# A change to a kernel

A Trainium2 kernel in raw Bass. Each change is traced through the code before it is run; then its result is given, and at the end why.

## The kernel

This version passes the check below. Parts that the changes do not touch are left out, as marked.

~~~python
from contextlib import ExitStack
import concourse.bass as bass
from concourse import mybir
F32 = mybir.dt.float32
F16 = mybir.dt.float16
BF16 = mybir.dt.bfloat16
I32 = mybir.dt.int32
ALU = mybir.AluOpType
ACT = mybir.ActivationFunctionType
AX = mybir.AxisListType
P = 128
BATCHES = 16
D = 256
# ... lines 14 to 19 left out
class Unit:
    def __init__(self, i, per, off, total, before=0, first=0):
        self.i, self.per, self.off, self.total = i, per, off, total
        self.before, self.first = before, first
        self.lane = off % per
    def lag(self, n):
        return Unit(self.i, self.per, self.off - n, self.total, self.before, self.first)
    def of(self, size):
        return Unit(self.i, self.per // size, self.off // size, self.total // size, self.before // size,
                    self.first)
    def count(self, each, extra=0):
        more = (self.before + self.off) * each + extra
        if isinstance(self.i, int):
            return self.i * self.per * each + more
        return Count(self.i * (self.per * each) + more, self.first * self.per * each + more)
# ... lines 35 to 40 left out
def wait(eng, sem, value):
    if isinstance(value, Count):
        assert value.least > 0, (sem, value.least)
        eng.wait_ge(sem, value.value)
    elif value > 0:
        eng.wait_ge(sem, value)
def wait_alone(core, eng, *signals):
    assert all(value.least > 0 for _, value in signals if isinstance(value, Count)), signals
    signals = [(sem, eng.to_reg(value.value) if isinstance(value, Count) else value) for sem, value in signals]
    if any(not isinstance(value, int) for _, value in signals):
        eng.wait_ge(core.consts_ready, 1)
    for sem, value in signals:
        if not isinstance(value, int) or value > 0:
            eng.wait_ge(sem, value)
def units(eng, total, per, lag, body, before=0, peeled=None):
# ... lines 56 to 63 left out
class Core:
# ... lines 65 to 71 left out
    def sb(self, name, shape, dt=F32):
        return self.ctx.enter_context(self.nc.sbuf_tensor(name, shape, dt))
    def local(self, name, shape, dt=F32):
        rows, *free = shape
        size = 1
        for n in free:
            size *= n
        words = -(-size * {F32: 4, I32: 4, F16: 2, BF16: 2}[dt] // 4)
        at, self.used = self.used, self.used + words
        assert self.used <= ARENA, (name, self.used)
        got = self.arena[0:rows, at:at + words]
        if dt != F32:
            got = got.bitcast(dt)
        names = " ".join(f"d{k}" for k in range(len(free)))
        if len(free) > 1:
            got = got.rearrange(f"p ({names}) -> p {names}", **{f"d{k}": n for k, n in enumerate(free)})
        return got
    def new_part(self):
        self.used = 0
    def sem(self, name):
        return self.ctx.enter_context(self.nc.semaphore(name))
    def bank(self, n, dt=F32):
        b = self.psum[:, n, :]
        return b if dt == F32 else b.bitcast(dt)
def end_part(core, n):
    def barrier(eng):
        eng.drain().then_inc(core.part_done, 1)
        eng.wait_ge(core.part_done, 5 * (n + 1))
    return barrier
def constants(core):
    c = core
    c.ident = c.sb("ident", [P, P])
    c.ident_b = c.sb("ident_b", [P, P], BF16)
    c.same_head = c.sb("same_head", [P, P])
# ... lines 106 to 135 stand in the diff
def part_a(core, x_in, ctx_in):
    c, nc = core, core.nc
# ... lines 138 to 141 left out
    TOTAL = BATCHES * PAIRS
    STATS, RSTD, ROWS, SQUARE, SUM, CTX, CLIP, LENGTH = 3, 4, 5, 7, 8, 9, 9, 10
    LOAD, CTX_OUT, UNIT, HIGH, LOW, STORE, GATHER = 1, 11, 11, 12, 13, 14, 16
# ... lines 145 to 152 stand in the diff
    stats = c.local("stats_a", [P, 2, 6])
    mv = c.local("mv_a", [P, 2, 2])
# ... lines 155 to 168 left out
    loaded = [c.sem(f"a_loaded{n}") for n in range(4)]
    stacked = [c.sem(f"a_stacked{n}") for n in range(2)]
    stored = [c.sem(f"a_stored{n}") for n in range(2)]
    res_loaded = [c.sem(f"a_res{n}") for n in range(2)]
    ctx_kept = [c.sem(f"a_ctx_kept{n}") for n in range(2)]
    kept = [c.sem(f"a_kept{n}") for n in range(2)]
    S = {n: c.sem("a_" + n) for n in (
        "var", "rstd", "y", "sq", "lengths", "clipped", "rlen",
        "unit", "high", "low", "vt", "v_evicted", "ctx_high", "ctx_low",
        "scores", "exps", "values", "out", "comb", "ratio", "ones")}
# ... lines 179 to 234 left out
    def pool(eng):
        eng.memset(v_t[:, :, :, :, :], 1.0).then_inc(S["ones"], 1)
        def body(u):
            b = batch_at(u, COMBINE)
            if b:
                p = b.lane % 2
                wait(eng, S["comb"], b.count(6, 6))
                wait(eng, kept[p], b.of(2).count(16))
                eng.tensor_tensor(x_out[:, p, :], comb[:, 3, :], comb[:, 5, :], ALU.mult).then_inc(S["ratio"], 1)
                wait(eng, S["ratio"], b.count(1, 1))
                wait(eng, res_loaded[p], b.of(2).count(16, 16))
                eng.tensor_tensor(x_out[:, p, :], x_out[:, p, :], x_res[:, p, :], ALU.add).then_inc(S["out"], 1)
        units(eng, TOTAL, 16, LAST + 1, body, peeled=PEELED)
# ... lines 248 to 293 left out
    def vector(eng):
        def body(u):
# ... lines 296 to 321 left out
            if b:
# ... lines 323 to 329 left out
                to = v_t[:, n, :, :, :].rearrange("p k (h s) d -> p k h s d", s=2)
# ... lines 331 to 336 left out
                eng.tensor_scalar(length[:, b.lane % 2, :], LEN_BANK, TINY, None, ALU.max).then_inc(S["clipped"], 1)
# ... lines 338 to 360 left out
    def tensor(eng):
        eng.wait_ge(c.consts_ready, 1)
        def body(u):
# ... lines 364 to 392 left out
            if v.live:
# ... lines 394 to 398 left out
                wait(eng, S["exps"], v.count(1, 1))
# ... lines 400 to 408 left out
class Ternary:
    def __init__(self, core, name, dram, k):
# ... lines 411 to 413 left out
        self.t = core.sb("t_" + name, [P, self.chunks, self.blocks * P], BF16)
        self.mean = None
def prepare_ternary(core, drams):
# ... lines 417 to 423 stand in the diff
    for m in M:
        m.mean = c.w_mean[:, m.k:m.k + 1]
# ... lines 426 to 436 stand in the diff
            eng.dma_start(r[:, 0:whole, :], m.dram[0:whole * P, :].rearrange("(b p) n -> p b n", p=P))\
               .then_inc(loaded[m.k], 16)
            if whole < m.blocks:
                eng.dma_start(r[0:m.outs - whole * P, whole, :], m.dram[whole * P:, :]).then_inc(loaded[m.k], 16)
# ... lines 441 to 447 stand in the diff
            eng.tensor_scalar(r[:, :, :], r[:, :, :], per[:, m.k:m.k + 1], ROUND, ALU.mult, ALU.add)\
               .then_inc(S["scaled"], 1)
    def vector(eng):
        for m, r in zip(M, raw):
            if m.outs % P:
                eng.memset(r[m.outs % P:, m.blocks - 1, :], 0.0).then_inc(S["padded"], 1)
        eng.wait_ge(S["padded"], sum(m.outs % P > 0 for m in M))
        for m, r in zip(M, raw):
            arrived(eng, m)
            eng.tensor_reduce(colsum[:, m.k:m.k + 1], r[:, :, :], AX.XY, ALU.add, apply_absolute_value=True)\
               .then_inc(S["sums"], 1)
        eng.wait_ge(S["total"], 1)
        for m in M:
            eng.tensor_scalar(m.mean, c.bank(7)[:, m.k:m.k + 1], 1.0 / (m.outs * m.ins), 1e-5, ALU.mult, ALU.max)\
               .then_inc(S["mean"], 1)
        for m in M:
            eng.wait_ge(S["mean"], m.k + 1)
            eng.reciprocal(per[:, m.k:m.k + 1], m.mean).then_inc(S["per"], 1)
        for m, r in zip(M, raw):
            eng.wait_ge(S["scaled"], m.k + 1)
            eng.tensor_scalar(r[:, :, :], r[:, :, :], ROUND - 1.0, ROUND + 1.0, ALU.max, ALU.min)\
               .then_inc(S["clipped"], 1)
        for n, (m, k, blocks) in enumerate(GROUPS):
            w = min(P, m.ins - k * P)
            eng.wait_ge(S["turned"], n + 1)
            eng.tensor_copy(m.t[0:w, k, blocks[0] * P:(blocks[-1] + 1) * P],
                            c.bank(n % BANKS, BF16)[0:w, 0:len(blocks) * P]).then_inc(S["evicted"], 1)
    def scalar(eng):
        for m, r, t in zip(M, raw, q):
# ... lines 477 to 487 stand in the diff
            if n >= BANKS:
                eng.wait_ge(S["evicted"], n - BANKS + 1)
            for j, blk in enumerate(blocks):
                t = eng.transpose(c.bank(n % BANKS, BF16)[0:w, P * j:P * j + P], q[m.k][:, blk, k * P:k * P + w],
                                  c.ident_b[:, :])
            t.then_inc(S["turned"], 1)
    return sync, pool, scalar, vector, tensor
def ffn_signals(c):
    S = {n: c.sem(f"ffn_{n}") for n in (
        "var", "rstd", "y", "gelu", "act", "out", "turned1", "turned2", "evicted1", "evicted2",
        "wide", "narrow")}
    for k in (1, 2):
        for s in ("ss", "mx", "ms", "inv", "am", "mul", "dq", "shift", "q"):
            S[s, k] = c.sem(f"ffn_{s}{k}")
    return (S, *([c.sem(f"ffn_{n}{p}") for p in range(2)] for n in ("loaded", "res_loaded", "kept")))
def part_ffn(core, name, up, gate, down, x_dram):
# ... lines 504 to 507 left out
    ROWS, SHIFT, WIDE_AT, ACTIVATE, INNER, DOWN, LAST = 1, 2, 3, 4, 5, 6, 7
# ... lines 509 to 519 left out
    q_t = {1: c.local("q1t_" + name, [P, 2, 2, P], BF16), 2: c.local("q2t_" + name, [P, 2, CHUNKS2, P], BF16)}
# ... lines 521 to 529 left out
        before = 0
    else:
        before = BATCHES
    S, loaded, res_loaded, kept = c.ffn_signals
    small_of = lambda s, k, p: small[s, k][:, p, :]
    HALF = WIDE // 2
    t1_bank = lambda p: c.bank(p, BF16)[:, 0:D]
# ... lines 537 to 544 left out
    def sync(eng):
        def body(u):
            p = u.lane
            if u.live:
                wait_alone(c, eng, (S["y"], u.count(1, -1)))
                eng.dma_start(x_b[:, p:p + 1, :], c.x_rows[:, bass.ds(u.number, 1), :]).then_inc(loaded[p], 16)
            v = u.lag(LAST - 2)
            if v.live:
                wait_alone(c, eng, (S["out"], v.count(1, -1)))
                eng.dma_start(x_res[:, v.lane:v.lane + 1, :], c.x_rows[:, bass.ds(v.number, 1), :])\
                   .then_inc(res_loaded[v.lane], 16)
            v = u.lag(LAST)
            if v.live:
                wait(eng, S["out"], v.count(1, 1))
                if x_dram is None:
                    eng.dma_start(c.x_rows[:, bass.ds(v.number, 1), :], x_out[:, v.lane:v.lane + 1, :])\
                       .then_inc(kept[v.lane], 16)
                else:
                    eng.dma_start(x_dram[bass.ds(v.number, 1), :, :].rearrange("a p n -> p (a n)"),
                                  x_out[:, v.lane, :]).then_inc(kept[v.lane], 16)
        units(eng, BATCHES, 2, LAST, body, before, peeled=PEELED)
        for p in range(2):
            eng.wait_ge(kept[p], 16 * ((before + BATCHES) // 2))
# ... lines 568 to 578 left out
    def pool(eng):
        def body(u):
            v = u.lag(ROWS)
            if v.live:
                wait(eng, S["var"], v.count(3, 3))
                wait(eng, S["y"], v.count(1, -1))
                eng.tensor_tensor(rstd[:, v.lane, :], var[:, v.lane, :], c.minus_half[:, 0:1], ALU.pow)\
                   .then_inc(S["rstd"], 1)
            if u.lag(SHIFT).live:
                power(eng, 1, u.lag(SHIFT))
            if u.lag(INNER).live:
                power(eng, 2, u.lag(INNER))
            if u.lag(SHIFT).live:
                shift(eng, 1, u.lag(SHIFT))
            if u.lag(INNER).live:
                shift(eng, 2, u.lag(INNER))
        units(eng, BATCHES, 2, LAST, body, before, peeled=PEELED)
    def scalar(eng):
# ... lines 597 to 606 left out
        def body(u):
# ... lines 608 to 610 left out
            if v.live:
                wait(eng, S["turned2"], v.count(1, 1))
                wait(eng, S["narrow"], v.count(1, -1))
                turned = T2_BANK[:, 0:CHUNKS2 * P].rearrange("p (k r) -> p k r", k=CHUNKS2)
# ... lines 615 to 621 left out
            if v.live:
                p = v.lane
                wait(eng, S["wide"], v.count(1, 1))
                if gate is None:
                    wait(eng, S["dq", 1], v.count(1, 1))
                    eng.activation(act1[:, p, :].rearrange("p (a n) -> p a n", a=2), up_banks(p), ACT.Gelu,
                                   scale=small_of("dq", 1, p)).then_inc(S["gelu"], 1)
# ... lines 629 to 632 left out
                else:
                    wait(eng, S["dq", 1], v.count(1, 1))
                    wait(eng, S["act"], v.count(1, -1))
                    eng.activation(act1[:, p, :].rearrange("p (a n) -> p a n", a=2), gate_banks(p), ACT.Silu,
                                   scale=dq_gate[:, p, :]).then_inc(S["gelu"], 1)
            if u.lag(ROWS).live:
                squares(1, u.lag(ROWS))
        units(eng, BATCHES, 2, LAST, body, before, peeled=PEELED)
    def vector(eng):
# ... lines 642 to 650 left out
        def top(k, v):
            p = v.lane
            wait(eng, S["inv", k], v.count(1, 1))
            wait(eng, S["mx", k], v.count(1, 1))
            eng.tensor_scalar(small_of("am", k, p), small_of("mx", k, p), small_of("inv", k, p), 1e-5,
                              ALU.mult, ALU.max).then_inc(S["am", k], 1)
        def over_top(k, v):
            wait(eng, S["am", k], v.count(2, 1))
            eng.reciprocal(small_of("ram", k, v.lane), small_of("am", k, v.lane)).then_inc(S["am", k], 1)
        def factor(k, v):
            p = v.lane
            wait(eng, S["am", k], v.count(2, 2))
            wait(eng, S["shift", k], v.count(1, -1))
            eng.tensor_scalar(small_of("mul", k, p), small_of("inv", k, p), small_of("ram", k, p), 127.0,
                              ALU.mult, ALU.mult).then_inc(S["mul", k], 1)
# ... lines 666 to 674 left out
        def quantise(k, v):
            p = v.lane
            wait(eng, S["shift", k], v.count(1, 1))
            if k == 1:
                wait(eng, S["turned1"], v.count(1, -1))
            else:
                wait(eng, S["turned2"], v.count(1, -1))
            eng.tensor_scalar(q[k][:, p, :], shifted[k][:, p, :], ROUND, 127.0, ALU.subtract, ALU.min)\
               .then_inc(S["q", k], 1)
# ... lines 684 to 688 left out
        def body(u):
            v = u.lag(LAST)
            if v.live:
# ... lines 692 to 694 left out
                wait(eng, res_loaded[p], v.of(2).count(16, 16))
                wait(eng, kept[p], v.of(2).count(16))
# ... lines 697 to 712 stand in the diff
                wait(eng, S["shift", 1], v.count(1, -1))
# ... lines 714 to 732 stand in the diff
                wait(eng, S["dq", 1], v.count(1, 1))
                wait(eng, S["shift", 2], v.count(1, -1))
# ... lines 735 to 745 stand in the diff
                wait(eng, S["var"], u.count(3))
                eng.bn_stats(stats[:, p, :], x_b[:, p, :]).then_inc(S["var"], 1)
            if inner_.live:
                worth(2, inner_, down)
# ... lines 750 to 760 left out
        units(eng, BATCHES, 2, LAST, body, before, peeled=PEELED)
    def tensor(eng):
        def body(u):
            w_ = u.lag(WIDE_AT)
# ... lines 765 to 789 left out
            if w_.live:
# ... lines 791 to 793 left out
                if gate is not None:
                    wait(eng, S["act"], w_.count(1))
# ... lines 796 to 802 left out
                mm.then_inc(S["wide"], 1)
        units(eng, BATCHES, 2, LAST, body, before, peeled=PEELED)
    return sync, pool, scalar, vector, tensor
HEADS, KV_HEADS, HEAD_DIM = 16, 4, 128
SHARE = HEADS // KV_HEADS
HALF = HEAD_DIM // 2
W_SCALE = 64.0
def prepare_attention(core, wq, wk, wv, wo, q_norm, k_norm, pos_ctx, pos_x, inv_freq):
    c = core
    c.wq_t = c.sb("wq_t", [P, 2, 2, HEADS * HEAD_DIM], F16)
    c.wkv_t = c.sb("wkv_t", [P, 2, 2, KV_HEADS, 2, HEAD_DIM], F16)
    c.wo_t = c.sb("wo_t", [P, 2, HEADS, D], F16)
# ... lines 815 to 823 stand in the diff
    pos_t = c.local("pos_t", [P, 2 * BATCHES])
    freq = c.local("freq", [P, HALF])
# ... lines 826 to 828 left out
    loaded = {n: c.sem("p_loaded_" + n) for n in ("wq", "wk", "wo", "rows", "pos")}
    S = {n: c.sem("p_" + n) for n in ("turned", "high", "low", "rows", "posf", "post", "postc", "freq", "trig",
                                      "norms", "angle", "abs")}
    BANKS = 4
    GROUPS = []
    for k in range(2):
        for a in range(0, HEADS, 4):
            GROUPS.append(("wq", [wq_raw[:, a + j, P * k:P * k + P] for j in range(4)],
                           [c.wq_t[:, s, k, P * a:P * a + 4 * P] for s in range(2)]))
        for kv in range(2):
            GROUPS.append(("wk", [wkv_raw[:, 4 * kv + j, P * k:P * k + P] for j in range(4)],
                           [c.wkv_t[:, s, k, :, kv, :] for s in range(2)]))
    for r in range(2):
        for a in range(0, HEADS, 4):
# ... lines 843 to 868 stand in the diff
        eng.wait_ge(S["abs"], 1)
        for kind in range(2):
# ... lines 871 to 877 stand in the diff
        eng.tensor_copy(pos_t[:, :], c.bank(6)[:, 0:2 * BATCHES]).then_inc(S["postc"], 1)
        eng.wait_ge(S["rows"], 1)
        wide = c.bank(5)[:, 0:2 * HEAD_DIM + HALF]
        eng.tensor_copy(freq[:, :], wide[:, 2 * HEAD_DIM:]).then_inc(S["freq"], 1)
        eng.tensor_scalar(c.norm_cos[:, 0, :], wide[:, 0:HEAD_DIM], HEAD_DIM**-0.5, None, ALU.mult)\
           .then_inc(S["trig"], 1)
        eng.tensor_copy(c.norm_cos[:, 1, :], wide[:, HEAD_DIM:2 * HEAD_DIM]).then_inc(S["trig"], 1)
        eng.wait_ge(S["trig"], 2)
        eng.tensor_copy(c.norm_sin[:, :, 0:HALF], c.norm_cos[:, :, 0:HALF]).then_inc(S["trig"], 1)
        eng.tensor_scalar(c.norm_sin[:, :, HALF:], c.norm_cos[:, :, HALF:], -1.0, None, ALU.mult)\
           .then_inc(S["trig"], 1)
        eng.wait_ge(S["postc"], 1)
        eng.wait_ge(S["freq"], 1)
        J = 2 * BATCHES
        eng.tensor_tensor(angle, pos_t[:, :].unsqueeze(2).broadcast_to([P, J, HALF]),
                          freq[:, :].unsqueeze(1).broadcast_to([P, J, HALF]), ALU.mult).then_inc(S["angle"], 1)
# ... lines 894 to 897 left out
        high, middle = 6.28125, 0.00193023681640625
        low = 6.283185307179586 - high - middle
        for n, part in enumerate((high, middle, low)):
            eng.wait_ge(S["angle"], 3 + n)
# ... lines 902 to 911 stand in the diff
           .then_inc(S["post"], 1)
# ... lines 913 to 918 stand in the diff
                eng.wait_ge(S["low"], n - BANKS + 1)
# ... lines 920 to 926 stand in the diff
    TOTAL = BATCHES * GROUPS
    PER = 8
    KEYS = 2 * P
    PROJ, ROPE, TURN, SCORE, EXPS, VALUE, OUT = 3, 4, 5, 5, 6, 7, 8
# ... lines 931 to 935 left out
    ctx_t = c.local("ctxt_c", [P, 2, 2, 2, P], F16)
# ... lines 937 to 947 left out
    sums = c.local("sums_c", [P, 6])
# ... lines 949 to 959 left out
    q_t = c.local("qt_c", [P, 2, 2, SHARE * P], F16)
    k_t = c.local("kt_c", [P, 2, 2, KEYS], F16)
    top = c.local("top_c", [P, 2, SHARE])
    bias = c.local("bias_c", [P, 2, SHARE])
    total = c.local("total_c", [P, 2, SHARE])
    share = c.local("share_c", [P, 2, SHARE])
# ... lines 966 to 974 left out
    S = {n: c.sem("c_" + n) for n in (
        "var", "rstd", "y", "yt", "yt_high", "yt_low", "tables",
        "q", "kv", "ms", "r", "q_cos", "q_rot", "k_raw", "k_n", "k_rot",
        "v_high", "v_low", "qt", "kt", "qt_high", "qt_low", "kt_high", "kt_low",
        "scores", "bias", "exps", "share", "probs", "pt_a", "pt_b", "pt_a_high", "pt_a_low",
        "pt_b_high", "pt_b_low", "attn", "at_high", "at_low", "o", "out")}
# ... lines 981 to 983 left out
    def sync(eng):
# ... lines 985 to 1008 left out
        units(eng, TOTAL, PER, LAST, body, peeled=2)
        for p in range(2):
            eng.wait_ge(kept[p], 16 * (BATCHES // 2))
    def pool(eng):
        def body(u):
            b = u.of(GROUPS)
            p = b.lane
            if u.lane % GROUPS == 1 and u.live:
                wait(eng, S["var"], b.count(3, 3))
                wait(eng, S["y"], b.count(1))
# ... lines 1019 to 1033 stand in the diff
                    eng.tensor_tensor(to[:, :, :, :], k_n[:, :, :, :], table["k"][:, wb.lane, :, :, :], ALU.mult)\
                       .then_inc(S["k_rot"], 1)
                wait(eng, S["kt"], w.count(1, -1))
                wait(eng, S["k_rot"], w.count(4, 2))
# ... lines 1038 to 1047 stand in the diff
            if u.lane % GROUPS != 0 and u.live:
                wait(eng, loaded[p], b.of(2).count(48, 48))
# ... lines 1050 to 1052 left out
                for trig, to, norm in ((0, turn_cos, c.norm_cos), (1, turn_sin, c.norm_sin)):
# ... lines 1054 to 1057 left out
                if u.lane % GROUPS == GROUPS - 1:
                    last.then_inc(S["tables"], 1)
        units(eng, TOTAL, PER, LAST, body)
    def scalar(eng):
        eng.preload_act_table_set("natural_log_exp_and_others")
        def exps(w, heads):
            if not w.live:
                return
            t = w.lane % 2
            wait(eng, S["bias"], w.count(2, 2))
            wait(eng, S["pt_b"], w.count(1, -1))
            wait(eng, S["share"], w.count(1, -1))
            for h in heads:
                eng.activation(probs[:, t, h, :], S_BANKS[:, h, :], ACT.Exp, bias=bias[:, t, h:h + 1],
                               scale=r[:, w.lane % 4, h:h + 1], accum_out=total[:, t, h:h + 1])\
                   .then_inc(S["exps"], 1)
        def body(u):
            w = u.lag(OUT)
            if w.live:
# ... lines 1077 to 1089 stand in the diff
                b = u.of(GROUPS)
                wait(eng, S["yt"], b.count(1, 1))
                wait(eng, S["q"], b.count(GROUPS, -GROUPS))
                eng.activation(y_t[:, b.lane, 0, :, :].rearrange("p k r -> p (k r)"), TB[:, KEYS:2 * KEYS], ACT.Copy)\
                   .then_inc(S["yt_high"], 1)
            w = u.lag(ROPE)
            if w.live:
                wait(eng, S["r"], w.count(1, 1))
                wait(eng, S["k_rot"], w.count(4))
                for n in range(2):
                    eng.activation(k_n[:, n, :, :].rearrange("p s f -> p (s f)"),
                                   k_raw[:, w.lane % 2, n, :, :].rearrange("p s f -> p (s f)"), ACT.Copy,
                                   scale=r[:, w.lane % 4, SHARE + n:SHARE + n + 1]).then_inc(S["k_n"], 1)
            w = u.lag(PROJ)
            if w.live:
# ... lines 1105 to 1121 stand in the diff
    def vector(eng):
        def body(u):
            w = u.lag(LAST)
            if w.lane % GROUPS == GROUPS - 1 and w.live:
                b = w.of(GROUPS)
                p = b.lane
                wait(eng, S["o"], b.count(GROUPS, GROUPS))
                wait(eng, res_loaded[p], b.of(2).count(16, 16))
                wait(eng, kept[p], b.of(2).count(16))
# ... lines 1131 to 1133 left out
            if w.live:
                t, wb = w.lane % 2, w.of(GROUPS)
                wait(eng, S["tables"], wb.count(1, 1))
# ... lines 1137 to 1162 left out
            if w.live:
                t = w.lane % 2
                wait(eng, S["kt_high"], w.count(1, 1))
                if u.lane % GROUPS == 2 and u.live:
                    wait(eng, S["yt_high"], u.of(GROUPS).count(1, 1))
                eng.tensor_tensor(k_t[:, t, 1, :], TB[:, 0:KEYS], k_t[:, t, 0, :], ALU.subtract).then_inc(S["kt_low"], 1)
            if u.lane % GROUPS == 2 and u.live:
                b = u.of(GROUPS)
                wait(eng, S["yt_high"], b.count(1, 1))
                high = y_t[:, b.lane, 0, :, :].rearrange("p k r -> p (k r)")
# ... lines 1173 to 1183 left out
            w = u.lag(PROJ)
            if w.live:
                wait(eng, S["v_high"], w.count(1, 1))
# ... lines 1187 to 1192 stand in the diff
                                 k_raw[:, w.lane % 2, n, :, :].rearrange("p s f -> p (s f)")).then_inc(S["ms"], 1)
            w = u.lag(EXPS)
            if w.live:
                t = w.lane % 2
                wait(eng, S["exps"], w.count(SHARE, SHARE))
                wait(eng, S["probs"], w.count(SHARE, -SHARE))
                eng.reciprocal(share[:, t, :], total[:, t, :]).then_inc(S["share"], 1)
# ... lines 1200 to 1220 left out
            w = u.lag(PROJ)
            if w.live:
# ... lines 1223 to 1230 stand in the diff
                                  ALU.mult, ALU.add).then_inc(S["ms"], 1)
            w = u.lag(SCORE)
            if w.live:
# ... lines 1234 to 1239 stand in the diff
                eng.scalar_tensor_tensor(bias[:, t, :], top[:, t, :], -1.0, r[:, w.lane % 4, 0:SHARE], ALU.mult, ALU.mult)\
                   .then_inc(S["bias"], 1)
        units(eng, TOTAL, PER, LAST, body, peeled=3)
    PASSES = ((0, 0), (0, 1), (1, 0))
    def tensor(eng):
        def body(u):
            w = u.lag(TURN)
            if w.live:
                t = w.lane % 2
                wait(eng, S["q_rot"], w.count(2, 2))
                wait(eng, S["pt_a_low"], w.count(1, -(VALUE - TURN)))
# ... lines 1251 to 1255 left out
            if u.lane % GROUPS == 2 and u.live:
                b = u.of(GROUPS)
                wait(eng, S["y"], b.count(1, 1))
                wait(eng, S["pt_b_low"], u.lag(VALUE).count(1))
# ... lines 1260 to 1355 left out
def program(nc, x, ctx_in, pos_ctx, pos_x, b_w1, b_w2, wq, wk, wv, wo, q_norm, k_norm, d_w1, d_w2, d_w3,
            inv_freq, out):
    with ExitStack() as ctx:
# ... lines 1359 to 1366 stand in the diff
            lambda: part_ffn(core, "d", core.ternary["d2"], core.ternary["d1"], core.ternary["d3"], out),
        )
        parts = []
        for n, make in enumerate(makers):
            core.new_part()
            parts.append((make(), end_part(core, n)))
        block = ctx.enter_context(nc.Block())
        @block.sync
        def _(eng):
            for (sync, _, _, _, _), barrier in parts:
# ... lines 1377 to 1379 left out
        def _(eng):
            constants_pool(eng)
            for (_, pool, _, _, _), barrier in parts:
# ... lines 1383 to 1385 left out
        def _(eng):
# ... lines 1387 to 1390 left out
        def _(eng):
# ... lines 1392 to 1396 left out
        def _(eng):
# ... lines 1398 to 1417 left out
~~~

## The check

Each version is built for the chip and then run in the instruction-level simulator with its race detector on. The run must end, and the outputs must be finite and agree with the reference within bounds. A version can fail by a data race, a semaphore race, a deadlock, NaN or inf, wrong values, a read of memory that it has not written, or a refusal by the build. The simulator fills memory that was never written with NaN and refuses most reads of bytes that still belong to an earlier tile.

## Change 1, to the kernel above

~~~diff
--- before.py
+++ after.py
@@ -106,30 +106,32 @@
     c.low_half = c.sb("low_half", [P, 1])
     c.high_half = c.sb("high_half", [P, 1])
     c.minus_half = c.sb("minus_half", [P, 16])
+    c.ones = c.sb("ones", [P, P])
     c.consts_ready = c.sem("consts_ready")
     step = c.sem("consts_step")
     def pool(eng):
         eng.memset(c.ident[:, :], 0.0).then_inc(step, 1)
         eng.memset(c.same_head[:, :], 1.0).then_inc(step, 1)
         eng.memset(c.minus_half[:, :], -0.5).then_inc(step, 1)
-        eng.wait_ge(step, 3)
+        eng.memset(c.ones[:, :], 1.0).then_inc(step, 1)
+        eng.wait_ge(step, 4)
         eng.affine_select(out=c.ident[:, :], in_=c.ident[:, :], compare_op=ALU.not_equal, fill=1.0,
                           base=0, pattern=[[-1, P]], channel_multiplier=1).then_inc(step, 1)
         same = c.same_head[:, :].rearrange("p (h d) -> p h d", d=16)
         eng.affine_select(out=same, in_=same, compare_op=ALU.is_ge, fill=0.0, base=0,
                           pattern=[[-16, 8], [0, 16]], channel_multiplier=1).then_inc(step, 1)
-        eng.wait_ge(step, 5)
+        eng.wait_ge(step, 6)
         eng.affine_select(out=same, in_=same, compare_op=ALU.is_ge, fill=0.0, base=15,
                           pattern=[[16, 8], [0, 16]], channel_multiplier=-1).then_inc(step, 1)
-        eng.wait_ge(step, 6)
+        eng.wait_ge(step, 7)
         eng.tensor_copy(c.ident_b[:, :], c.ident[:, :]).then_inc(step, 1)
         even = c.same_head[:, :].rearrange("p (h d) -> p h d", d=32)
         eng.tensor_tensor(c.low_half[:, :], even[:, 0, 0:1], even[:, 1, 0:1], ALU.add).then_inc(step, 1)
-        eng.wait_ge(step, 8)
+        eng.wait_ge(step, 9)
         eng.tensor_tensor(c.high_half[:, :], even[:, 2, 0:1], even[:, 3, 0:1], ALU.add).then_inc(step, 1)
-        eng.wait_ge(step, 9)
+        eng.wait_ge(step, 10)
         eng.tensor_tensor(c.low_half[:, :], c.low_half[:, :], c.high_half[:, :], ALU.add).then_inc(step, 1)
-        eng.wait_ge(step, 10)
+        eng.wait_ge(step, 11)
         eng.tensor_scalar(c.high_half[:, :], c.low_half[:, :], -1.0, 1.0, ALU.mult, ALU.add)\
            .then_inc(c.consts_ready, 1)
     return pool
@@ -145,8 +147,6 @@
     SCORE, VALUES = 21, 22
     RESIDUAL, COMBINE, LAST = 25, 26, 27
     PEELED = 2
-    c.x_rows = c.sb("x_rows", [P, BATCHES, D])
-    c.ctx_t = c.sb("ctx_t", [P, BATCHES, 2, 2 * P], F16)
     split_dram = nc.dram_tensor("split_scratch", [2, 2, P, 2 * D], F16, kind="Internal").ap()
     x_a = c.local("x_a", [P, 4, D])
     yc = c.local("yc_a", [P, 4, 2, D])
@@ -417,7 +417,6 @@
     c = core
     M = [Ternary(c, name, dram, k) for k, (name, dram) in enumerate(drams)]
     c.ternary = {m.name: m for m in M}
-    c.ones = c.sb("ones_w", [P, P])
     colsum = c.local("colsum_w", [P, len(M)])
     c.w_mean = c.sb("w_mean", [P, len(M)])
     per = c.local("per_w", [P, len(M)])
@@ -426,11 +425,11 @@
     raw = [c.local("raw_" + m.name, [P, m.blocks, m.ins]) for m in M]
     q = [c.local("q_" + m.name, [P, m.blocks, m.ins], BF16) for m in M]
     loaded = [c.sem(f"w_loaded{m.k}") for m in M]
-    S = {n: c.sem("w_" + n) for n in ("cleared", "padded", "sums", "total", "mean", "per", "scaled", "clipped", "quant",
+    S = {n: c.sem("w_" + n) for n in ("padded", "sums", "total", "mean", "per", "scaled", "clipped", "quant",
                                       "turned", "evicted")}
     GROUPS = [(m, k, range(a, min(a + 8, m.blocks))) for m in M for k in range(m.chunks)
               for a in range(0, m.blocks, 8)]
-    BANKS = 4
+    BANKS = 3
     def sync(eng):
         for m, r in zip(M, raw):
             whole = m.outs // P
@@ -441,7 +440,6 @@
     def arrived(eng, m):
         eng.wait_ge(loaded[m.k], 32 if m.outs % P else 16)
     def pool(eng):
-        eng.memset(c.ones[:, :], 1.0).then_inc(S["cleared"], 1)
         for m, r in zip(M, raw):
             eng.wait_ge(S["per"], m.k + 1)
             arrived(eng, m)
@@ -477,11 +475,10 @@
             eng.wait_ge(S["clipped"], m.k + 1)
             eng.activation(t[:, :, :], r[:, :, :], ACT.Copy, bias=-ROUND).then_inc(S["quant"], 1)
     def tensor(eng):
-        eng.wait_ge(S["cleared"], 1)
+        eng.wait_ge(c.consts_ready, 1)
         eng.wait_ge(S["sums"], len(M))
         eng.matmul(c.bank(7)[:, 0:len(M)], c.ones[:, :], colsum[:, :], start=True, stop=True)\
            .then_inc(S["total"], 1)
-        eng.wait_ge(c.consts_ready, 1)
         for n, (m, k, blocks) in enumerate(GROUPS):
             w = min(P, m.ins - k * P)
             eng.wait_ge(S["quant"], m.k + 1)
@@ -697,16 +694,14 @@
                 eng.scalar_tensor_tensor(x_out[:, p, :], DOWN_BANK, small_of("dq", 2, p), x_res[:, p, :],
                                          ALU.mult, ALU.add).then_inc(S["out"], 1)
             inner_, shift_, wide_, rows_, down_ = (u.lag(n) for n in (INNER, SHIFT, WIDE_AT, ROWS, DOWN))
+            if down_.live:
+                quantise(2, down_)
+            if wide_.live:
+                quantise(1, wide_)
             if inner_.live:
                 wait(eng, S["act"], inner_.count(1, 1))
                 largest(2, inner_)
                 mean_square(2, inner_)
-            if wide_.live:
-                quantise(1, wide_)
-            if down_.live:
-                quantise(2, down_)
-            if inner_.live:
-                top(2, inner_)
             if rows_.live:
                 v, p = rows_, rows_.lane
                 wait(eng, S["rstd"], v.count(1, 1))
@@ -714,19 +709,26 @@
                 wait(eng, S["ss", 1], v.count(1, -1))
                 eng.tensor_scalar(y[:, p, :], x_b[:, p, :], mv[:, p, 0:1], rstd[:, p, :], ALU.subtract, ALU.mult)\
                    .then_inc(S["y"], 1)
+            if wide_.live:
+                p = wide_.lane
+                wait(eng, S["turned1"], wide_.count(1, 1))
+                wait(eng, S["wide"], wide_.count(1, -1))
+                eng.tensor_copy(q_t[1][:, p, :, :].rearrange("p k r -> p (k r)"), t1_bank(p)).then_inc(S["evicted1"], 1)
+            if inner_.live:
+                top(2, inner_)
+            if shift_.live:
+                top(1, shift_)
             if inner_.live:
                 over_top(2, inner_)
             if shift_.live:
-                top(1, shift_)
+                over_top(1, shift_)
             if inner_.live:
                 factor(2, inner_)
             if shift_.live:
-                over_top(1, shift_)
+                factor(1, shift_)
             if rows_.live:
                 wait(eng, S["y"], rows_.count(1, 1))
                 largest(1, rows_)
-            if shift_.live:
-                factor(1, shift_)
             v = u.lag(ACTIVATE)
             if gate is not None and v.live:
                 wait(eng, S["gelu"], v.count(1, 1))
@@ -735,11 +737,6 @@
                 eng.scalar_tensor_tensor(act2[:, v.lane, :].rearrange("p (a n) -> p a n", a=2), up_banks(v.lane),
                                          small_of("dq", 1, v.lane), act1[:, v.lane, :].rearrange("p (a n) -> p a n", a=2),
                                          ALU.mult, ALU.mult).then_inc(S["act"], 1)
-            if wide_.live:
-                p = wide_.lane
-                wait(eng, S["turned1"], wide_.count(1, 1))
-                wait(eng, S["wide"], wide_.count(1, -1))
-                eng.tensor_copy(q_t[1][:, p, :, :].rearrange("p k r -> p (k r)"), t1_bank(p)).then_inc(S["evicted1"], 1)
             if u.live:
                 p = u.lane
                 wait(eng, loaded[p], u.of(2).count(16, 16))
@@ -815,9 +812,9 @@
     c.trig = c.sb("trig", [P, BATCHES, 4, HALF])
     c.norm_cos = c.sb("norm_cos", [P, 2, HEAD_DIM])
     c.norm_sin = c.sb("norm_sin", [P, 2, HEAD_DIM])
-    wq_raw = c.local("raw_wq", [P, 4096]).rearrange("p (b n) -> p b n", n=D)
+    wq_raw = c.x_rows[:, :, :]
     wkv_raw = c.local("raw_wkv", [P, 2048]).rearrange("p (b n) -> p b n", n=D)
-    wo_raw = c.local("raw_wo", [P, 4096]).rearrange("p (b n) -> p b n", b=2)
+    wo_raw = c.ctx_t[:, :, :, :].rearrange("p b s n -> p (b s n)").bitcast(F32).rearrange("p (b n) -> p b n", b=2)
     rows = c.local("rows_w", [1, 2 * HEAD_DIM + HALF])
     pos_i = c.local("pos_i", [2 * BATCHES, P], I32)
     pos_f = c.local("pos_f", [2 * BATCHES, P])
@@ -843,26 +840,24 @@
             GROUPS.append(("wo", [wo_raw[:, r, P * (a + j):P * (a + j) + P] for j in range(4)],
                            [c.wo_t[:, s, a:a + 4, P * r:P * r + P] for s in range(2)]))
     NEEDS = {"wq": 16, "wk": 32, "wo": 16}
-    bank = lambda n: c.bank(n % BANKS)
+    bank = lambda n: c.bank(3 + n % BANKS)
     shaped = lambda n: (bank(n) if GROUPS[n][0] == "wq" else bank(n).rearrange("p (a n) -> p a n", a=4))
-    def sync(eng):
+    def sync_tables(eng):
         eng.dma_start(pos_i[0:BATCHES, :], pos_ctx).then_inc(loaded["pos"], 16)
         eng.dma_start(pos_i[BATCHES:2 * BATCHES, :], pos_x).then_inc(loaded["pos"], 16)
         for n, w in enumerate((q_norm, k_norm)):
             eng.dma_start(rows[:, HEAD_DIM * n:HEAD_DIM * n + HEAD_DIM], w.rearrange("(a n) -> a n", a=1))\
                .then_inc(loaded["rows"], 16)
         eng.dma_start(rows[:, 2 * HEAD_DIM:], inv_freq).then_inc(loaded["rows"], 16)
+    def sync_weights(eng):
         eng.dma_start(wq_raw, wq.rearrange("(b p) n -> p b n", p=P)).then_inc(loaded["wq"], 16)
         for n, w in enumerate((wk, wv)):
             eng.dma_start(wkv_raw[:, 4 * n:4 * n + 4, :], w.rearrange("(b p) n -> p b n", p=P))\
                .then_inc(loaded["wk"], 16)
         eng.dma_start(wo_raw, wo.rearrange("(b p) n -> p b n", p=P)).then_inc(loaded["wo"], 16)
-    def pool(eng):
+    def pool_tables(eng):
         eng.memset(half_pi[:, :], 1.5707963267948966).then_inc(S["norms"], 1)
-    def scalar(eng):
-        for n, (w, _, to) in enumerate(GROUPS):
-            eng.wait_ge(S["turned"], n + 1)
-            eng.activation(to[0], shaped(n), ACT.Copy, scale=W_SCALE).then_inc(S["high"], 1)
+    def scalar_tables(eng):
         eng.wait_ge(S["norms"], 1)
         eng.wait_ge(S["angle"], 8)
         eng.activation(turns, angle, ACT.Abs).then_inc(S["abs"], 1)
@@ -871,7 +866,11 @@
             part = slice(BATCHES * kind, BATCHES * kind + BATCHES)
             eng.activation(c.trig[:, :, 2 * kind + 1, :], angle[:, part, :], ACT.Sin)
             eng.activation(c.trig[:, :, 2 * kind, :], turns[:, part, :], ACT.Sin, scale=-1.0, bias=half_pi[:, :])
-    def vector(eng):
+    def scalar_weights(eng):
+        for n, (w, _, to) in enumerate(GROUPS):
+            eng.wait_ge(S["turned"], n + 1)
+            eng.activation(to[0], shaped(n), ACT.Copy, scale=W_SCALE).then_inc(S["high"], 1)
+    def vector_tables(eng):
         eng.wait_ge(loaded["pos"], 32)
         eng.tensor_copy(pos_f[:, :], pos_i[:, :]).then_inc(S["posf"], 1)
         eng.wait_ge(S["post"], 1)
@@ -902,10 +901,11 @@
             eng.scalar_tensor_tensor(angle, turns, -part, angle, ALU.mult, ALU.add).then_inc(S["angle"], 1)
         eng.wait_ge(S["angle"], 6)
         eng.tensor_scalar(angle, angle, 3.1415925, -3.1415925, ALU.min, ALU.max).then_inc(S["angle"], 2)
+    def vector_weights(eng):
         for n, (w, _, to) in enumerate(GROUPS):
             eng.wait_ge(S["high"], n + 1)
             eng.scalar_tensor_tensor(to[1], shaped(n), W_SCALE, to[0], ALU.mult, ALU.subtract).then_inc(S["low"], 1)
-    def tensor(eng):
+    def tensor_tables(eng):
         eng.wait_ge(c.consts_ready, 1)
         eng.wait_ge(S["posf"], 1)
         eng.transpose(c.bank(6)[:, 0:2 * BATCHES], pos_f[:, :], c.ident[0:2 * BATCHES, 0:2 * BATCHES])\
@@ -913,6 +913,10 @@
         eng.wait_ge(loaded["rows"], 48)
         eng.matmul(c.bank(5)[:, 0:2 * HEAD_DIM + HALF], c.ones[0:1, :], rows[:, :], start=True, stop=True)\
            .then_inc(S["rows"], 1)
+    def tensor_weights(eng):
+        eng.wait_ge(S["postc"], 1)
+        eng.wait_ge(S["freq"], 1)
+        eng.wait_ge(S["trig"], 2)
         for n, (w, blocks, _) in enumerate(GROUPS):
             eng.wait_ge(loaded[w], NEEDS[w])
             if n >= BANKS:
@@ -920,7 +924,20 @@
             for j, blk in enumerate(blocks):
                 t = eng.transpose(bank(n)[:, P * j:P * j + P], blk, c.ident[:, :])
             t.then_inc(S["turned"], 1)
-    return sync, pool, scalar, vector, tensor
+    return ((sync_tables, pool_tables, scalar_tables, vector_tables, tensor_tables),
+            (sync_weights, None, scalar_weights, vector_weights, tensor_weights))
+def prepare(core, ternary, attention):
+    core.x_rows = core.sb("x_rows", [P, BATCHES, D])
+    core.ctx_t = core.sb("ctx_t", [P, BATCHES, 2, 2 * P], F16)
+    quantise = prepare_ternary(core, ternary)
+    tables, weights = prepare_attention(core, *attention)
+    def in_turn(n):
+        def engine(eng):
+            for program in (tables[n], quantise[n], weights[n]):
+                if program:
+                    program(eng)
+        return engine
+    return tuple(in_turn(n) for n in range(5))
 def part_c(core):
     c = core
     GROUPS = KV_HEADS
@@ -1019,15 +1036,21 @@
                 eng.tensor_tensor(rstd[:, :], var[:, :], c.minus_half[:, 0:1], ALU.pow).then_inc(S["rstd"], 1)
             w = u.lag(ROPE)
             if w.live:
-                t, lane, wb = w.lane % 2, w.lane % 4, w.of(GROUPS)
+                t, lane = w.lane % 2, w.lane % 4
                 wait(eng, S["ms"], w.count(10, 10))
                 wait(eng, S["exps"], w.count(SHARE, -3 * SHARE))
                 eng.tensor_tensor(r[:, lane, :], ms[:, t, :], c.minus_half[:, 0:6], ALU.pow).then_inc(S["r"], 1)
+            w = u.lag(ROPE)
+            if w.live:
+                t = w.lane % 2
                 wait(eng, S["q_cos"], w.count(2, 2))
                 wait(eng, S["qt"], w.count(1, -1))
                 for s in range(2):
                     eng.tensor_tensor(q_rot[:, t, :, s, :], q_cos[:, t, :, s, :], q_sin[:, t, :, 1 - s, :], ALU.add)\
                        .then_inc(S["q_rot"], 1)
+            w = u.lag(ROPE)
+            if w.live:
+                t, wb = w.lane % 2, w.of(GROUPS)
                 wait(eng, S["k_n"], w.count(2, 2))
                 wait(eng, S["k_rot"], w.count(4))
                 for to, table in ((k_cos, turn_cos), (k_sin, turn_sin)):
@@ -1038,10 +1061,10 @@
                 for s in range(2):
                     eng.tensor_tensor(k_rot[:, t, :, s, :], k_cos[:, :, s, :], k_sin[:, :, 1 - s, :], ALU.add)\
                        .then_inc(S["k_rot"], 1)
-            v_ = u.lag(EXPS)
-            if v_.live:
-                t = v_.lane % 2
-                wait_alone(c, eng, (S["share"], v_.count(1, 1)))
+            w = u.lag(EXPS)
+            if w.live:
+                t = w.lane % 2
+                wait_alone(c, eng, (S["share"], w.count(1, 1)))
                 for h in range(SHARE):
                     eng.tensor_scalar(probs[:, t, h, :], probs[:, t, h, :], share[:, t, h:h + 1], P_SCALE,
                                       ALU.mult, ALU.mult).then_inc(S["probs"], 1)
@@ -1077,13 +1100,17 @@
                 wait(eng, S["attn"], w.count(1, 1))
                 wait(eng, S["o"], w.count(1, -1))
                 eng.activation(a_t[:, w.lane % 2, 0, :], A_BANK, ACT.Copy, scale=A_SCALE).then_inc(S["at_high"], 1)
-            exps(u.lag(EXPS), (0, 1))
+            exps(u.lag(EXPS), (0,))
+            exps(u.lag(EXPS), (1,))
             w = u.lag(TURN)
             if w.live:
                 t = w.lane % 2
                 wait(eng, S["qt"], w.count(1, 1))
                 wait(eng, S["scores"], w.count(1, -1))
                 eng.activation(q_t[:, t, 0, :], TA, ACT.Copy).then_inc(S["qt_high"], 1)
+            w = u.lag(TURN)
+            if w.live:
+                t = w.lane % 2
                 wait(eng, S["kt"], w.count(1, 1))
                 eng.activation(k_t[:, t, 0, :], TB[:, 0:KEYS], ACT.Copy).then_inc(S["kt_high"], 1)
             if u.lane % GROUPS == 2 and u.live:
@@ -1105,17 +1132,23 @@
                 wait(eng, S["kv"], w.count(1, 1))
                 wait(eng, S["attn"], w.count(1, -7))
                 eng.activation(v[:, w.lane % 8, 0, :, :], kv_view[:, :, 1, :], ACT.Copy).then_inc(S["v_high"], 1)
+            w = u.lag(PROJ)
+            if w.live:
                 wait(eng, S["k_n"], w.count(2, -2))
                 wait(eng, S["ms"], w.count(10, -10))
                 eng.activation(k_raw[:, w.lane % 2, :, :, :].rearrange("p n s f -> p n (s f)"), kv_view[:, :, 0, :],
                                ACT.Copy).then_inc(S["k_raw"], 1)
-            exps(u.lag(EXPS), (2, 3))
+            exps(u.lag(EXPS), (2,))
+            exps(u.lag(EXPS), (3,))
             w = u.lag(VALUE)
             if w.live:
                 t = w.lane % 2
                 wait(eng, S["pt_a"], w.count(1, 1))
                 wait(eng, S["attn"], w.count(1, -1))
                 eng.activation(p_t[:, t, 0, 0, :], TA, ACT.Copy).then_inc(S["pt_a_high"], 1)
+            w = u.lag(VALUE)
+            if w.live:
+                t = w.lane % 2
                 wait(eng, S["pt_b"], w.count(1, 1))
                 eng.activation(p_t[:, t, 0, 1, :], TB, ACT.Copy).then_inc(S["pt_b_high"], 1)
         units(eng, TOTAL, PER, LAST, body)
@@ -1187,6 +1220,8 @@
                 wait(eng, S["k_raw"], w.count(1, 1))
                 eng.tensor_tensor(v[:, w.lane % 8, 1, :, :], kv_view[:, :, 1, :], v[:, w.lane % 8, 0, :, :], ALU.subtract)\
                    .then_inc(S["v_low"], 1)
+            w = u.lag(PROJ)
+            if w.live:
                 wait(eng, S["ms"], w.count(10, -1))
                 for n in range(2):
                     eng.bn_stats(head_stats[:, SHARE + n, :, :].rearrange("p a b -> p (a b)"),
@@ -1223,8 +1258,12 @@
                 wait(eng, S["ms"], w.count(10, 7))
                 eng.scalar_tensor_tensor(squares[:, :, :], squares[:, :, :], float(HALF), head_stats[:, :, :, 2],
                                          ALU.mult, ALU.add).then_inc(S["ms"], 1)
+            w = u.lag(PROJ)
+            if w.live:
                 wait(eng, S["ms"], w.count(10, 8))
                 eng.tensor_tensor(sums[:, :], squares[:, :, 0], squares[:, :, 1], ALU.add).then_inc(S["ms"], 1)
+            w = u.lag(PROJ)
+            if w.live:
                 wait(eng, S["ms"], w.count(10, 9))
                 wait(eng, S["r"], w.count(1, -1))
                 eng.tensor_scalar(ms[:, w.lane % 2, :], sums[:, :], 1.0 / HEAD_DIM, 1e-6 * W_SCALE * W_SCALE,
@@ -1234,6 +1273,9 @@
                 t = w.lane % 2
                 wait(eng, S["scores"], w.count(1, 1))
                 eng.tensor_reduce(top[:, t, :], S_BANKS, AX.X, ALU.max).then_inc(S["bias"], 1)
+            w = u.lag(SCORE)
+            if w.live:
+                t = w.lane % 2
                 wait(eng, S["bias"], w.count(2, 1))
                 wait(eng, S["r"], w.count(1, 1))
                 wait(eng, S["exps"], w.count(SHARE, -SHARE))
@@ -1359,8 +1401,8 @@
         core = Core(nc, ctx)
         constants_pool = constants(core)
         makers = (
-            lambda: prepare_ternary(core, [("b1", b_w1), ("b2", b_w2), ("d1", d_w1), ("d2", d_w2), ("d3", d_w3)]),
-            lambda: prepare_attention(core, wq, wk, wv, wo, q_norm, k_norm, pos_ctx, pos_x, inv_freq),
+            lambda: prepare(core, [("b1", b_w1), ("b2", b_w2), ("d1", d_w1), ("d2", d_w2), ("d3", d_w3)],
+                            (wq, wk, wv, wo, q_norm, k_norm, pos_ctx, pos_x, inv_freq)),
             lambda: part_a(core, x, ctx_in),
             lambda: part_ffn(core, "b", core.ternary["b1"], None, core.ternary["b2"], None),
             lambda: part_c(core),
~~~

### Trace

1. Hunks in order.
 - constants: new SBUF `c.ones`; Pool `step` counts shifted by one.
 - part_a: allocation of `x_rows` and `ctx_t` removed.
 - ternary: `ones_w` and `cleared` removed; `BANKS` 4 to 3; tensor waits `consts_ready` first.
 - ffn vector: the two quantises swapped and moved before `largest(2)`; the `t1_bank` eviction moved before the tops; top/over_top/factor interleaved.
 - attention preparation: `wq_raw` and `wo_raw` alias `x_rows` and `ctx_t`; banks become 3 to 6; each engine but Pool split into tables and weights.
 - new `prepare` joins both preparations into one part.
 - part_c: blocks split, `v_` renamed, `exps` called per head.
 - makers: one entry fewer.

2. Constants. Four memsets give `step` 4, and wait 4 follows. Two affine_selects give 6, wait 6. The third gives 7, wait 7. The copy and `low_half` give 9, wait 9; `high_half` gives 10, wait 10; the second `low_half` gives 11, wait 11. Only then does `consts_ready` rise. Every threshold equals the full total issued so far, so none can be met by a partial set. `ones` is covered by the wait for 4. Both readers, the ternary matmul and the rows matmul, follow `wait_ge(c.consts_ready, 1)` on tensor.

3. Aliased shapes. `x_rows` is 16 x 256 = 4096 fp32 words per partition. `wq` is 2048 rows by 256, so 16 blocks of 256: equal. `ctx_t` is 16 x 2 x 256 = 8192 fp16 = 4096 fp32 words; with b=2 that is 2 x 2048, matching `wo`, whose groups slice columns up to 16 x 128 = 2048. Each allocation exists before `prepare_attention` reads its name, because `prepare` makes them first.

4. Are the aliased bytes still needed when part_a fills them? The readers are the tensor transposes in `tensor_weights`. The part ends with `eng.drain().then_inc(core.part_done, 1)` on all five engines and a wait for 5*(n+1). Each weight load is waited on through `loaded[w]`, 16, 32 or 16. These bytes have no reader before the loads. The part index comes from `enumerate`, so one fewer part keeps the thresholds right.

5. Arena. Ternary locals and attention locals now share one `used` count, since `new_part` is called once. That keeps them disjoint. The sum grows by `raw_wkv` 2048 words, rows 320, positions and angles. `ARENA` and the matrix sizes are left out, so the total cannot be formed.

6. PSUM in the joined part. Tables use bank 6 (transpose) and bank 5 (rows). Ternary uses bank 7 and banks 0 to 2. Weights use 3 + n%4: 3, 4, 5, 6, 3 and so on. Could weights group 2 (bank 5) or group 3 (bank 6) collide with Vector reading the tables? Bank 6 is read by the copy incrementing `postc`; bank 5 by `freq` and the first two `trig` operations. `tensor_weights` waits for `postc` 1, `freq` 1, `trig` 2. The third `trig` increment is issued only after Vector's own wait for 2, so 2 means exactly those two reads. Ordered.

7. Bank reuse. Ternary n=3 reuses bank 0 after `evicted` 1, n=4 reuses bank 1 after 2; the formula uses the same `BANKS`, and eviction uses `n % BANKS`. Weights n=4 reuses bank 3 after `low` 1, and `low` waits for `high`, so Scalar, Vector and tensor are serial there.

8. Deadlock in the joined part? All engines run tables, quantise, weights.
 - Tables: Vector waits `loaded`, then `post` and `rows` from tensor tables, which need `posf` and loads. Scalar waits `norms` from Pool and `angle` 8, reached by six increments and a final one of 2; lines 894 to 897 are left out, but the moved cut is behind that final operation. No printed tables wait is met by a later phase.
 - Quantise: sums, total, mean, per, scaled, clipped, quant, turned, evicted: a chain within the phase.
 - Weights: turned, high, low. The same phase order on every engine gives no cycle.
 - Tuples: five functions each, with None skipped by `if program`.

9. Ffn, moved quantises, body u. `quantise(2, u-6)` waits for `shift` of u-6, which Pool issues as INNER in body u-1, whose `mul` Vector issued in body u-1. `turned2` with -1 means u-8. `quantise(1, u-3)` likewise needs Pool's SHIFT stage of body u-1. Neither depends on `largest(2, u-5)`. First trips: at u=3 only wide, shift, rows and u are live; `shift` of unit 0 came from body 2. At the last trip, u-7 = 15, only `out` is live.

10. Ffn, moved eviction. It waits `turned1` of u-3, which needs `q` 1 of u-3, issued earlier in this body, and `wide` through u-5, from an earlier body. Could tensor be held by the gated wait `act`, `w_.count(1)`, meaning act of u-4, which Vector now issues after the eviction? That wait stands in the wide matmul, which comes after its own transpose, since the matmul reads the evicted `q_t`. So turned1, evict, act, wide has no cycle. The transpose lines 765 to 789 are left out; a down transpose there would need `q` 2 of u-6, now issued first.

11. Did the old eviction order supply something now lost? Formerly `evicted1` came after act of u-4 had been issued, and its read of `up_banks`. The matmul with a gate waits for `act` explicitly. Without a gate, the old order included `wait(S["act"], inner_.count(1, 1))` for u-5, the unit of the same lane as u-3; in the new body that wait still precedes the eviction. Preserved.

12. Interleaved top, over_top, factor. Each has explicit waits: `inv` and `mx`, then `am` 2n+1, then `am` 2n+2 and `shift`. Pool runs power 1, power 2, shift 1, shift 2. `ms` 2 is issued before `top(2)`, so `inv` 2 can come. `y` is still after `quantise(1)` and keeps its wait `S["shift", 1], v.count(1, -1)`. `largest(1, u-1)` writes the other lane from `top(1, u-2)`.

13. Part_c. The Pool ROPE split: the first piece uses `t, lane`, the second `t`, the third `t, wb`; all are assigned. `exps` repeats waits with identical thresholds and issues heads in order 0, 1, then 2, 3, with `exps` incremented once each. The PROJ and SCORE splits redefine `w` and `t` with no operation moved. Renaming `v_` to `w` touches no later printed read.

14. Weighing. No printed line yields a cycle, a lost guard or an unwritten read. The riskiest new access is the weight transpose into banks 5 and 6, closed by the `postc`, `freq` and `trig` waits; next is the early `t1_bank` eviction, closed by its dependence on `turned1` only. The residual risk is the unseen arena limit. The forecast is a pass.

Verdict before the run: it passes the check (chance of passing: 85 in 100).

### Result

The version passed the check.

## Why change 1 passed

A near version failed with a data race:

~~~text
RaceCondition: Single-core race (core 0)
READ(ones_w) without proper synchronization with prior op WRITE(ones_w) which is Pool instruction #18, but this READ is only synchronized with Pool instructions through #16.
Prior Instruction I-902 :  PL Memset out=[dt.float32@ones_w_set:[[128, 128], [1, 128]]] mode=Const constant=1065353216  update:S[w_cleared]++1
Current Instruction I-7996 :  PE Matmult wait:S[p_loaded_rows]>=48 out=[dt.float32@psum_set+2560:[[4096, 128], [1, 320]]] in=[dt.float32@arena_set+14922:[[20480, 1], [1, 320]], dt.float32@ones_w_set:[[128, 1], [1, 128]]] start_tensor_calc=True stop_tensor_calc=True tile_size=(32, 128) tile_position=(0, 0)  update:S[p_rows]++1
~~~

From that version to this one (the hunks that bear on the fault; 2 others are left out):

~~~diff
--- before.py
+++ after.py
@@ -107,4 +107,5 @@
     c.high_half = c.sb("high_half", [P, 1])
     c.minus_half = c.sb("minus_half", [P, 16])
+    c.ones = c.sb("ones", [P, P])
     c.consts_ready = c.sem("consts_ready")
     step = c.sem("consts_step")
@@ -113,5 +114,6 @@
         eng.memset(c.same_head[:, :], 1.0).then_inc(step, 1)
         eng.memset(c.minus_half[:, :], -0.5).then_inc(step, 1)
-        eng.wait_ge(step, 3)
+        eng.memset(c.ones[:, :], 1.0).then_inc(step, 1)
+        eng.wait_ge(step, 4)
         eng.affine_select(out=c.ident[:, :], in_=c.ident[:, :], compare_op=ALU.not_equal, fill=1.0,
                           base=0, pattern=[[-1, P]], channel_multiplier=1).then_inc(step, 1)
@@ -416,5 +418,4 @@
     M = [Ternary(c, name, dram, k) for k, (name, dram) in enumerate(drams)]
     c.ternary = {m.name: m for m in M}
-    c.ones = c.sb("ones_w", [P, P])
     colsum = c.local("colsum_w", [P, len(M)])
     c.w_mean = c.sb("w_mean", [P, len(M)])
@@ -440,5 +441,4 @@
         eng.wait_ge(loaded[m.k], 32 if m.outs % P else 16)
     def pool(eng):
-        eng.memset(c.ones[:, :], 1.0).then_inc(S["cleared"], 1)
         for m, r in zip(M, raw):
             eng.wait_ge(S["per"], m.k + 1)
@@ -476,9 +476,8 @@
             eng.activation(t[:, :, :], r[:, :, :], ACT.Copy, bias=-ROUND).then_inc(S["quant"], 1)
     def tensor(eng):
-        eng.wait_ge(S["cleared"], 1)
+        eng.wait_ge(c.consts_ready, 1)
         eng.wait_ge(S["sums"], len(M))
         eng.matmul(c.bank(7)[:, 0:len(M)], c.ones[:, :], colsum[:, :], start=True, stop=True)\
            .then_inc(S["total"], 1)
-        eng.wait_ge(c.consts_ready, 1)
         for n, (m, k, blocks) in enumerate(GROUPS):
             w = min(P, m.ins - k * P)
~~~

The weakest place is the rows matmul, which now runs before the ternary phase. `in_turn` puts `tables[n]` first, and `tensor_tables` reads `c.ones[0:1, :]` after waiting only for `consts_ready`, `posf` and `loaded["rows"]`.

In the near version the ones were written by the ternary Pool program, `eng.memset(c.ones[:, :], 1.0).then_inc(S["cleared"], 1)`. The one wait on `cleared` stood in the ternary tensor program, behind that matmul. The message names this pair: I-902, the Pool Memset of `ones_w` (#18), and I-7996, the PE Matmult with the wait `p_loaded_rows` >= 48. PE was ordered with Pool only through #16.

Here the memset is in `constants`, counted by `step`. `eng.wait_ge(step, 4)` needs all four memsets, and `consts_ready` is incremented later on that path. The `consts_ready` wait in `tensor_tables` therefore orders the write before the read. This rule comes from the code and the message: a semaphore covers only writes that precede its increment.

In the kernel before change 1 the ternary preparation was an earlier part. Its tensor program waited for `cleared`, and `end_part` separated it from the rows matmul.

Banks 5 and 6, shared by tables and weights, are kept apart by the waits for `postc`, `freq` and `trig` in `tensor_weights`.

On a chip. No chip run of this version is shown, and a pass in the simulator leaves that open.

The trace in hindsight. The forecast was right. Step 2 decided it: thresholds 4, 6, 7, 9, 10 and 11 recount correctly, and both readers of `ones` follow `consts_ready`. Step 6 closes banks 5 and 6. Step 14 is false in "closed by its dependence on `turned1` only": the eviction also has `wait(eng, S["wide"], wide_.count(1, -1))`. Step 5 left the arena total open; the pass settles that it fits. Step 4's "These bytes have no reader before the loads" leans on left-out definitions of `angle` and `turns`; `sync_weights` has no wait for the tables, and the pass settles that doubt for the checker. Step 10 rests on left-out transpose lines, which the pass likewise settles for the checker.

To carry over. When phases are merged or reordered within one part, check for each shared constant that the first reader's wait covers the write in the new order, since a wait that stays in a later phase does not protect it.
